# A change to a kernel

A Trainium2 kernel in raw Bass. Each change is traced through the code before it is run; then its result is given, and at the end why.

## The inputs

The reference program's inputs, by name, type and shape:

~~~text
x: float32 [625, 1024]
src: int32 [10625]
dst: int32 [10625]
edge_type_8: int32 [10625]
edge_weight: float32 [10625]
L0_gnn_W: float32 [1024, 1024]
L0_mix_Wq: float32 [1024, 1024]
L0_mix_Wk: float32 [1024, 1024]
L0_mix_Wv: float32 [1024, 1024]
L0_mix_proj: float32 [1024, 256]
L0_ffn_router_w: float32 [1024, 16]
L0_ffn_router_b: float32 [16]
L0_ffn_w_gate: float32 [16, 1024, 1408]
L0_ffn_w_up: float32 [16, 1024, 1408]
L0_ffn_w_down: float32 [16, 1408, 1024]
L0_ffn_sw_gate: float32 [1024, 1408]
L0_ffn_sw_up: float32 [1024, 1408]
L0_ffn_sw_down: float32 [1408, 1024]
L1_gnn_weight: float32 [8, 1024, 1024]
L1_gnn_root: float32 [1024, 1024]
L1_gnn_bias: float32 [1024]
L1_gnn_w_gate: float32 [2048, 1024]
L1_gnn_b_gate: float32 [1024]
L1_mix_Wqkv: float32 [1024, 3072]
L1_mix_bqkv: float32 [3072]
L1_mix_Wout: float32 [1024, 1024]
L1_mix_bout: float32 [1024]
L1_mix_omega: float32 [64, 256]
L1_ffn_w_router: float32 [1024, 8]
L1_ffn_w1: float32 [8, 1024, 64]
L1_ffn_w3: float32 [8, 1024, 64]
L1_ffn_w2: float32 [8, 64, 1024]
L1_ffn_ws1: float32 [1024, 64]
L1_ffn_ws3: float32 [1024, 64]
L1_ffn_ws2: float32 [64, 1024]
~~~

## The kernel

This version passes the check below. Parts that the changes do not touch are left out, as marked.

~~~python
import concourse.bass as bass
from concourse import mybir
ALU = mybir.AluOpType
ACT = mybir.ActivationFunctionType
F32 = mybir.dt.float32
F32R = mybir.dt.float32r
BF16 = mybir.dt.bfloat16
I32 = mybir.dt.int32
U32 = mybir.dt.uint32
U16 = mybir.dt.uint16
I16 = mybir.dt.int16
AX = mybir.AxisListType.X
N, D, T, TP = 625, 1024, 5, 125
NT, H = 628, 314
KD = D // 128
EC = 85
# ... lines 17 to 22 stand in the diff
FB = F0 // 128
NF1 = 5
EPS = 1e-5
SLAB = 212800
# ... lines 27 to 32 stand in the diff
    def __init__(self, nc, name, step=1):
        self.name, self.sem, self.step, self.n, self.at = name, nc.alloc_semaphore(name), step, 0, {}
    def up(self, *keys):
        self.n += self.step
        for k in keys:
            self.at[k] = self.n
        return self.sem, self.step
class Quiet:
# ... lines 41 to 45 left out
    def snap(self, *a, **k):
        return 0
# ... lines 48 to 50 left out
    def wait_ge(self, sig, *key):
        v = sig.n if not key else sig.at.get(key[0], 0) if self.counting else sig.at[key[0]]
        if v > self.had.get(sig.name, 0):
            self.e.wait_ge(sig.sem, v)
            self.had[sig.name] = v
class Banks:
    def __init__(self, nc):
        self.ps = nc.alloc_psum_tensor("ps", [128, 8, 512], F32)
# ... lines 59 to 61 left out
        self.next, self.held, self.group, self.need, self.outs = 0, set(), {}, {}, {}
        self.last = [None] * 8
    def count(self):
        n = [0] * 8
        for key, got in self.group.items():
# ... lines 67 to 71 left out
    def take(self, key, n=1, wide=1):
        got, at = [], self.next
# ... lines 74 to 82 left out
        self.next = at
# ... lines 84 to 87 left out
        self.group[key] = got
        return got
    def before(self, key, i=None):
        return self.need[key][i] if i is not None else [x for y in self.need[key] for x in y]
    def out(self, key, i=0, tag=None):
        self.outs.setdefault((key, i), []).append(tag)
        return self.emptied[self.group[key][i]].sem, 1
    def done(self, key, i=0, tag=None):
        return self.emptied[self.group[key][i]], (key, i, tag)
    def empty(self, key, i=0):
        return self.emptied[self.group[key][i]], ("all", key, i)
    def one(self, b, rows=128, a=0, n=512):
        return self.ps[0:rows, b, a:a + n]
    def two(self, b, rows=slice(0, 128)):
        return self.ps[rows, b:b + 2, 0:H]
# ... lines 103 to 107 left out
    def __init__(self, key, src, n, region, keep=None, pool=False, raw=None):
        self.key, self.src, self.n, self.region, self.keep, self.pool, self.raw = key, src, n, region, keep, pool, raw
class Weights:
    def __init__(self, m):
        self.m, self.all, self.of = m, [], {}
    def add(self, key, src, n, region, **how):
        self.of[key] = len(self.all)
        self.all.append(Chunk(key, src, n, region, **how))
    def place(self, raws, rings):
        for r in range(4):
            mine = [c for c in self.all if c.region == r]
            was, held, slot, i = {}, {}, 0, 0
# ... lines 120 to 133 left out
    def due(self, key, done, ahead=None):
        i = self.of[key]
        r = self.all[i].region
        end = min(i + (ahead or len(self.rings[r])), len(self.all))
# ... lines 138 to 142 left out
        self.nc, self.base, self.size = nc, (nc.sbuf_base + 31) // 32 * 32, size
        nc.alloc_sbuf_tensor("slab", [128, size // 4], F32)
    def at(self, name, off, n, dt=F32):
        assert off % 32 == 0 and off + n * (2 if dt in (BF16, U16, I16) else 4) <= self.size, (name, off, n)
        return self.nc.alloc_sbuf_tensor_at(name, [128, n], dt, offset=self.base + off)[:, :]
def mm(e, out, l, r, start, stop):
    return e.matmul(out, l, r, start=start, stop=stop, skip_group_check=True)
# ... lines 150 to 155 left out
def tt(e, out, x, y, op):
    return e.tensor_tensor(out, x, y, op)
def ts(e, out, x, s1, s2, op0, op1=None):
    return e.tensor_scalar(out, x, s1, s2, op0) if op1 is None else e.tensor_scalar(out, x, s1, s2, op0, op1)
def stt(e, out, x, s, y, op0, op1):
    return e.scalar_tensor_tensor(out=out, in0=x, scalar=s, in1=y, op0=op0, op1=op1)
def lo_of(e, lo, src, hi):
    return e.tensor_tensor(lo, src, hi.bitcast(F32), ALU.subtract)
def rows(ap, k):
    return ap.rearrange("p (t d) -> p t d", t=k)
def two(ap):
    return ap.rearrange("p (i n) -> p i n", i=2)
def W2(a, lo, hi, half):
    return a[lo * 128:hi * 128, half * 512:(half + 1) * 512].rearrange("(k p) c -> p k c", p=128)
class Program:
    def __init__(self, nc, a, out):
        self.nc, self.a, self.out = nc, a, out
# ... lines 173 to 179 stand in the diff
        self.ei = nc.dram_tensor("scr_ei", (E0 * C0 + 2 * N, D), F32).ap()
        self.eo = nc.dram_tensor("scr_eo", (E0 * C0, D), F32).ap()
        self.ps = Banks(nc)
# ... lines 183 to 185 left out
        for f0, n in self.width.items():
            for f in range(f0, f0 + n):
# ... lines 188 to 197 stand in the diff
        self.oR1 = o; o += 2 * 5120 * 4
        self.oR2 = o; o += 2 * 5024 * 4 + 64
# ... lines 200 to 205 left out
        def at(name, off, n, dt=F32):
            m[name] = M.at(name, off, n, dt)
        def pair(name, off, n):
            at(name + "_h", off, n, F32R)
            at(name + "_l", off + (n * 4 + 31) // 32 * 32, n, F32R)
        R1, R2, R3, U, W = self.oR1, self.oR2, self.oR3, self.oU, self.oW
# ... lines 212 to 229 left out
        pair("proj", U, 2048)
        pair("xk", R3, 2048)
        pair("g", R3, 2048)
        pair("gq", U, 2048)
        pair("kv0", R3, 2048)
        pair("kf", R3 + 16384, 1280)
# ... lines 236 to 253 stand in the diff
        at("y", R1, T * D)
        for i, n in enumerate(("s1", "s2")):
            pair(n, R1 + 20480 + i * 8000, 4 * S2)
            at(n, R1 + 20480 + i * 8000 + 4000, 4 * S2)
        pair("s5", R1 + 36480, 4 * TP)
# ... lines 259 to 262 left out
        places = {("B11", 0): W + 16384, ("B11", 1): W + 20480, ("T1", 0): W + 24576, ("T1", 1): W, ("T2", 0): W + 4096, ("T2", 1): W + 8192,
# ... lines 264 to 333 left out
        at("self", U + 7680, NF1 * 128)
        o = [self.oS]
        def small(name, n, dt=F32):
            at(name, o[0], n, dt)
            o[0] += (n * (2 if dt == BF16 else 4) + 31) // 32 * 32
# ... lines 339 to 345 stand in the diff
        small("ones", 128, F32R)
        small("trib", 128, BF16)
        small("oneb", 128, BF16)
# ... lines 349 to 353 left out
        B = o[0]
        small("et1", 1280)
# ... lines 356 to 366 stand in the diff
        S1 = o[0]
        for n in ("srcf", "dstf", "typf", "w", "bk", "blk"):
            small(n, EC)
        small("dat", EC * 4)
        small("gblk", NG)
# ... lines 372 to 404 left out
    def s(self, name):
        if name not in self.sigs:
            self.sigs[name] = Sig(self.nc, name)
        return self.sigs[name]
    def landed(self, name):
        name = "landed_" + RAWS.get(name, name)
        if name not in self.sigs:
            self.sigs[name] = Sig(self.nc, name, 16)
        return self.sigs[name]
    def weights(self):
        a, m = self.a, self.m
        W = self.W = Weights(m)
# ... lines 417 to 516 left out
        for sig in self.sigs.values():
# ... lines 518 to 576 left out
    def sync(self, e):
        q = Line(e, self.counting)
        a, m = self.a, self.m
        for i, n in enumerate(("src", "dst", "edge_type_8")):
            e.dma_start(m["ei"][0:TP, i * EC:(i + 1) * EC], a[n].rearrange("(p c) -> p c", p=TP)).then_inc(*self.landed(n).up(0))
        e.dma_start(m["cst"][:, 128:176], a["cst"][:, 128:176]).then_inc(*self.landed("cst").up(0))
        e.dma_start(m["w"][0:TP, :], a["edge_weight"].rearrange("(p c) -> p c", p=TP)).then_inc(*self.landed("edge_weight").up(0))
        e.dma_start(m["bcol"], a["bcol"]).then_inc(*self.landed("bcol").up(0))
# ... lines 585 to 591 stand in the diff
                    e.dma_start(rows(self.x, T)[i:j, t, :], a["x"][t * TP + i:t * TP + j, :]).then_inc(*self.landed(f"x{t}").up(0))
# ... lines 593 to 609 left out
            dst = c.at.rearrange("p (k c) -> p k c", k=c.src.shape[1]) if len(c.src.shape) == 3 else c.at
# ... lines 611 to 624 left out
    def a_high(self, q, key, ahead=None):
# ... lines 626 to 633 left out
        elif c.key in (("rw1", 0), ("zgate", 1, 0, 3)):
# ... lines 635 to 645 left out
    def v_low(self, q, key, ahead=None):
# ... lines 647 to 664 left out
    def t_pair(self, q, key):
        b, = self.ps.take(key, 1, 2)
        for emptied in self.ps.before(key):
            q.wait_ge(*emptied)
        return self.ps.halves(b)
    def t_trn(self, q, key, name="T"):
        outs = self.t_pair(q, key)
        hi, lo = self.t_chunk(q, key)
# ... lines 673 to 677 left out
        group = (name, *more, h)
# ... lines 679 to 689 left out
        group = (name, *more, h)
# ... lines 691 to 717 left out
        self.ps.held = set()
# ... lines 719 to 723 left out
    def v_add_x(self, q, group, h, stats=None):
# ... lines 725 to 735 left out
    def v_stats(self, q, L, t, c):
        o = self.m["st"][0:TP, t * 12 + c * 6:t * 12 + c * 6 + 6]
# ... lines 738 to 740 left out
    def v_aggregate(self, q, t):
# ... lines 742 to 748 stand in the diff
                q.wait_ge(self.landed("cst_all"), 0)
# ... lines 750 to 753 left out
        self.ps.held = set()
    def t_feature(self, q, n, o):
        e, m, ps = q.e, self.m, self.ps
# ... lines 757 to 762 left out
        hi, lo = self.t_chunk(q, (n, o))
# ... lines 764 to 768 left out
    def t_count(self, q, name, nb, scan):
        e, m, ps = q.e, self.m, self.ps
        tot = scan[0:TP, EC - 1:nb * EC:EC]
        b, = ps.take(("counts", name), 1)
        for emptied in ps.before(("counts", name)):
            q.wait_ge(*emptied)
        q.wait_ge(self.s("sorted"), (name, "scan"))
        q.wait_ge(self.s("sorted"), "trib")
        mm(e, ps.one(b, TP, 0, nb), m["trib"][0:TP, 0:TP], tot, True, True)
        mm(e, ps.one(b, TP, 64, nb), m["oneb"][0:TP, 0:TP], tot, True, True).then_inc(*self.s("sort_sums").up(name))
# ... lines 779 to 812 left out
    def v_features(self, q):
        e, m, S = q.e, self.m, self.s("sorted")
        srcf, dstf, typf, w_, bk, blk = (m[n][0:TP, :] for n in ("srcf", "dstf", "typf", "w", "bk", "blk"))
# ... lines 816 to 818 left out
        e.memset(m["zrow"], 0.0).then_inc(*self.s("row_of_zeros").up(0))
        q.wait_ge(self.landed("src"), 0)
        e.tensor_copy(srcf, m["ei"][0:TP, 0:EC]).then_inc(*S.up("srcf"))
        q.wait_ge(self.landed("dst"), 0)
        e.tensor_copy(dstf, m["ei"][0:TP, EC:2 * EC]).then_inc(*S.up("dstf"))
        q.wait_ge(self.landed("edge_type_8"), 0)
        e.tensor_copy(typf, m["ei"][0:TP, 2 * EC:]).then_inc(*S.up("typf"))
        q.wait_ge(S, "srcf")
        ts(e, blk, srcf, float(TP), None, ALU.is_ge).then_inc(*S.up())
# ... lines 828 to 852 stand in the diff
            for c in range(2):
                self.v_stats(q, 0, t, c)
            self.v_aggregate(q, t)
            if 0 < t < T - 1:
# ... lines 857 to 863 stand in the diff
           bucket.unsqueeze(1).to_broadcast([TP, nb, EC]), ALU.is_equal).then_inc(*self.s("sorted").up())
    def v_rank(self, q, name, a, b, soh, ssc):
        c = slice(a * EC, b * EC)
        q.wait_ge(self.s("sorted"))
        q.e.tensor_tensor_scan(self.m[ssc][0:TP, c], self.m["oneb"][0:TP, 0:1].to_broadcast([TP, (b - a) * EC]), self.m[soh][0:TP, c],
                               0.0, ALU.mult, ALU.add).then_inc(*self.s("sorted").up((name, "scan")))
    def v_ends(self, q, name, nb, size, scan):
        e, m, ps, S = q.e, self.m, self.ps, self.s("sorted")
        nch, end, base, n32, one, had = (m[n][0:TP, i:i + nb] for n, i in (("lg", 0), ("lg", nb), ("pr", 0), ("n32", 0), ("o1", 0), ("o2", 0)))
        group = ("counts", name)
        b = ps.group[group][0]
        before, total = ps.one(b, TP, 0, nb), ps.one(b, TP, 64, nb)
        own = m[scan][0:TP, EC - 1:nb * EC:EC]
        e.memset(one, 1.0).then_inc(*S.up())
        q.wait_ge(self.s("sort_sums"), name)
        e.tensor_copy(end, total).then_inc(*S.up())
        tt(e, had, before, own, ALU.add).then_inc(*S.up())
        q.wait_ge(S)
        e.tensor_copy(nch, end).then_inc(*S.up())
        e.tensor_copy(base, before).then_inc(*ps.out(group))
        q.wait_ge(S)
        q.wait_ge(*ps.done(group))
        tt(e, nch[:, 1:], end[:, 1:], end[:, 0:nb - 1], ALU.subtract).then_inc(*S.up())
        tt(e, base[:, 1:], base[:, 1:], had[:, 0:nb - 1], ALU.subtract).then_inc(*S.up())
        q.wait_ge(S)
        ts(e, nch, nch, 1.0, 1.0 / size, ALU.max, ALU.mult).then_inc(*S.up())
        q.wait_ge(S)
        ts(e, n32, nch, 0.5 - 0.5 / size, None, ALU.add).then_inc(*S.up())
        q.wait_ge(S)
        e.tensor_copy(nch, n32).then_inc(*S.up())
        q.wait_ge(S)
        e.tensor_tensor_scan(end, one, nch, 0.0, ALU.mult, ALU.add).then_inc(*S.up())
        q.wait_ge(S)
        tt(e, nch, end, nch, ALU.subtract).then_inc(*S.up())
        q.wait_ge(S)
        ts(e, nch, nch, float(size), -1.0, ALU.mult, ALU.add).then_inc(*S.up())
        q.wait_ge(S)
        tt(e, base, base, nch, ALU.add).then_inc(*S.up())
# ... lines 902 to 912 stand in the diff
        ts(e, off, at[0:1, :], float(unit), None, ALU.mult).then_inc(*S.up(key))
    def v_placed(self, q, name, a, b, base):
        e, m, S = q.e, self.m, self.s("sorted")
        soh, ssc, st = {"weighted": ("wsoh", "wssc", "wst"), "related": ("soh", "ssc", "st1")}[name]
        of = lambda n: m[n][0:TP, a * EC:b * EC].rearrange("p (b c) -> p b c", b=b - a)
        st = m[st][0:TP, 0:(b - a) * EC].rearrange("p (b c) -> p b c", b=b - a)
        q.wait_ge(S)
        tt(e, st, of(ssc), base[:, a:b].unsqueeze(2).to_broadcast([TP, b - a, EC]), ALU.add).then_inc(*S.up())
        q.wait_ge(S)
# ... lines 922 to 927 stand in the diff
        e, S = q.e, self.s("sorted")
        idx = idx[0:TP, :]
        q.wait_ge(S)
        ts(e, idx, pos, 1.0 / 128, 1.0 / 256 - 0.5, ALU.mult, ALU.add).then_inc(*S.up())
        q.wait_ge(S)
        e.tensor_copy(tmp, idx).then_inc(*S.up())
        q.wait_ge(S)
        stt(e, pos, tmp, -128.0, pos, ALU.mult, ALU.add).then_inc(*S.up())
        q.wait_ge(S)
        stt(e, pos, pos, float(nch), tmp, ALU.mult, ALU.add).then_inc(*S.up())
        q.wait_ge(S)
        e.tensor_copy(idx, pos).then_inc(*S.up(key))
    def v_sort(self, q, step):
        e, m, S = q.e, self.m, self.s("sorted")
        srcf, dstf, typf, bk, blk = (m[n][0:TP, :] for n in ("srcf", "dstf", "typf", "bk", "blk"))
        dat = m["dat2"][0:TP, :].rearrange("p (c f) -> p c f", f=4)
# ... lines 944 to 964 left out
        if step == 6:
            self.v_index(q, bk, blk, NW, m["idx"], "idx")
        if step == 7:
            self.v_groups(q, self.ends[0], m["gblk"][0:TP, :], m["goff"][0:1, :], D, "goff")
    def p_sort(self, q):
# ... lines 970 to 976 stand in the diff
        q.wait_ge(self.s("sorted"), "dat")
# ... lines 978 to 984 stand in the diff
        q.wait_ge(self.landed("no_edges"), 1)
        e.dma_start(m["se"], wedges).then_inc(*self.landed("sorted_edges").up(0))
    def p_scatter(self, q, part):
        q.wait_ge(self.s("sorted"), "goff")
        for c in range(part * 10, min(part * 10 + 10, EC)):
            to = bass.IndirectOffsetOnAxis(ap=self.m["idx"][0:TP, c:c + 1].bitcast(U32), axis=0)
            q.e.indirect_dma_start(self.d_edges, to, self.m["dat2"][0:TP, 4 * c:4 * c + 4], None).then_inc(*self.landed("edges").up(c))
# ... lines 992 to 1004 left out
    def t_turn_norm(self, q, L, t):
        e, ps = q.e, self.ps
        buf, _ = self.layernorm_of(L)
        key = ("ln", L, t)
# ... lines 1009 to 1054 left out
        ps = self.ps
# ... lines 1056 to 1062 left out
        S = self.s("deviation")
# ... lines 1064 to 1067 left out
        S = self.s("deviation")
# ... lines 1069 to 1086 left out
        key = ("ln", L, t)
# ... lines 1088 to 1128 left out
        m, ps = self.m, self.ps
# ... lines 1130 to 1140 left out
    def t_mix0(self, q):
        e, m, ps = q.e, self.m, self.ps
        S = self.s("mix0_sums")
# ... lines 1144 to 1159 left out
        for k in range(KD):
# ... lines 1161 to 1167 left out
            ins.then_inc(*S.up(("xk", k)))
        q.wait_ge(*ps.done("Wq", 3, "low"))
        for c in range(2):
            outs = self.t_pair(q, ("qf", c))
            for k in range(KD):
                w = slice(k * 256 + c * 128, k * 256 + (c + 1) * 128)
# ... lines 1174 to 1180 stand in the diff
        for k in range(KD):
            hi, lo = self.t_chunk(q, ("WvT", k))
            q.wait_ge(*ps.done(("xk", k), 0, "low"))
            for c in range(2):
                w = slice(k * 256 + c * 128, k * 256 + (c + 1) * 128)
# ... lines 1186 to 1191 stand in the diff
        q.wait_ge(self.s("sorted"), "ones")
        q.wait_ge(self.s("elu_low"), ("qf", 1, 1))
# ... lines 1194 to 1199 left out
    def t_num(self, q, h, t):
        m, ps = self.m, self.ps
        key = ("num", h, t)
        b, = ps.take(key, 1)
        for emptied in ps.before(key):
            q.wait_ge(*emptied)
        q.wait_ge(*ps.done("kv", 3, "low"))
        for c in range(2):
            w = slice(c * 1024 + h * 512, c * 1024 + (h + 1) * 512)
            ins = mm3(q.e, [ps.one(b, TP)], self.Tt(c, t, "qf"), [(m["kv0_h"][:, w], m["kv0_l"][:, w])], c == 0, c == 1)
        ins.then_inc(*self.s("mix0_sums").up(key))
# ... lines 1211 to 1213 left out
    def a_elu_exp(self, q, piece):
        group, h, _, x0, x1, hi, _ = piece
# ... lines 1216 to 1220 left out
    def a_elu_high(self, q, piece):
        group, h, _, x0, x1, hi, _ = piece
        q.wait_ge(*self.ps.done(group, 0, h))
        q.e.activation(hi, x1, ACT.Copy).then_inc(*self.s("elu_high").up((*group, h)))
    def a_mix0(self, q):
        e, m, ps = q.e, self.m, self.ps
# ... lines 1227 to 1234 left out
        for k in range(KD):
            q.wait_ge(self.s("mix0_sums"), ("xk", k))
            e.activation(m["xk_h"][:, k * 256:(k + 1) * 256], ps.one(ps.group["xk", k][0], 128, 0, 256), ACT.Copy).then_inc(*ps.out(("xk", k), 0, "high"))
        for piece in pieces[T:]:
            self.a_elu(q, piece)
        for h in range(2):
            for i in range(4):
                self.a_high(q, ("W0", h, i))
            for t in range(T):
                q.wait_ge(self.s("product"), ("W0", h, "t", t))
# ... lines 1245 to 1250 stand in the diff
        q.wait_ge(self.s("row_of_zeros"), 0)
        e.dma_start(self.ei[0:E0 * C0, :].rearrange("(p r) (c d) -> p (r c) d", p=112, d=128),
                    m["zrow"][0:112, :].unsqueeze(1).to_broadcast([112, 112, 128])).then_inc(*self.landed("no_tokens").up(0))
# ... lines 1254 to 1264 left out
        group, h, src, x0, x1, hi, lo = piece
        key = (*group, h)
# ... lines 1267 to 1275 left out
        e, ps = q.e, self.ps
        group, h, src, x0, x1, hi, lo = piece
        key = (*group, h)
# ... lines 1279 to 1283 left out
    def v_mix0(self, q):
        e, m, ps = q.e, self.m, self.ps
# ... lines 1286 to 1301 left out
        for h in range(2):
            for i in range(4):
                self.v_low(q, ("W0", h, i))
                self.v_sort(q, 4 * h + i)
            for t in range(T):
                hi, lo = self.spread(h, t)
                q.wait_ge(*ps.done(("W0", h), t, "high"))
# ... lines 1309 to 1335 stand in the diff
        q.wait_ge(self.s("mix0_sums"), key)
# ... lines 1337 to 1408 stand in the diff
            if t == T - 1:
                for s in range(3):
                    self.t_turn_norm(q, 1, s)
# ... lines 1412 to 1436 stand in the diff
                q.wait_ge(self.s("aggregated"), ("half", t, h))
# ... lines 1438 to 1447 left out
    def t_route(self, q, R, step):
        e, m, ps = q.e, self.m, self.ps
        if step == 0:
            key = (("rw", "rw1")[R], 0)
            outs = self.t_pair(q, key)
            both, _ = self.t_chunk(q, key)
# ... lines 1454 to 1501 left out
        e, m, ps, S = q.e, self.m, self.ps, self.s("routed")
# ... lines 1503 to 1514 left out
        both = m["lg2"][0:TP, :].rearrange("p (t e) -> p t e", t=T)
# ... lines 1516 to 1558 left out
        e, m, S = q.e, self.m, self.s("routed")
# ... lines 1560 to 1571 left out
        e, m, ps, S = q.e, self.m, self.ps, self.s("routed")
# ... lines 1573 to 1626 left out
        e, m, ps = q.e, self.m, self.ps
# ... lines 1628 to 1644 left out
        e, m, ps = q.e, self.m, self.ps
# ... lines 1646 to 1695 left out
        ps, xin = self.ps, self.m["xin"]
# ... lines 1697 to 1704 left out
        ps = self.ps
# ... lines 1706 to 1717 left out
        ps = self.ps
# ... lines 1719 to 1727 left out
        ps = self.ps
# ... lines 1729 to 1740 left out
        e, m, ps = q.e, self.m, self.ps
# ... lines 1742 to 1789 left out
        hi, _, src = self.entered(x, j)
# ... lines 1791 to 1797 left out
        hi, lo, src = self.entered(x, j)
# ... lines 1799 to 1805 left out
        hi, _, src = self.turned(x, j)
# ... lines 1807 to 1811 left out
        hi, lo, src = self.turned(x, j)
# ... lines 1813 to 1825 left out
        e, m, ps = q.e, self.m, self.ps
# ... lines 1827 to 1868 left out
        end = len(self.units)
# ... lines 1870 to 1880 left out
        m, ps = self.m, self.ps
# ... lines 1882 to 1934 left out
        m, ps = self.m, self.ps
# ... lines 1936 to 1939 left out
        key = ("sum", g)
# ... lines 1941 to 1956 left out
        off, to = m[f"go{c % 2}"], m[f"gs{c % NS}"]
# ... lines 1958 to 1964 left out
        q.e.activation(to, off, ACT.Relu, bias=m["sd"][:, 0:1], scale=-1.0).then_inc(*self.s("row_targets").up(c))
# ... lines 1966 to 1976 left out
        m, ps = self.m, self.ps
# ... lines 1978 to 2019 left out
        ps = self.ps
# ... lines 2021 to 2029 left out
        src = W2(self.a["rel"][r], 2 * i, 2 * i + 2, int(n[2]) - 1)
        q.e.dma_start(self.m[f"{n}_{j}"].rearrange("p (k c) -> p k c", k=2), src).then_inc(*self.landed(f"{n}_{j}").up(r))
    def s_blocks(self, q):
        for j, key in ((0, ("rel", 0, 1, 2)), (1, ("rel", 0, 1, 3))):
# ... lines 2034 to 2054 left out
        e, m, ps = q.e, self.m, self.ps
# ... lines 2056 to 2087 left out
        m, ps = self.m, self.ps
# ... lines 2089 to 2095 left out
        m, ps = self.m, self.ps
        key = ("k", p, s)
# ... lines 2098 to 2106 left out
        m, ps = self.m, self.ps
        key = ("q", p, s)
# ... lines 2109 to 2117 left out
        m, ps = self.m, self.ps
        key = ("kv", p, s)
# ... lines 2120 to 2131 left out
        ps = self.ps
        key = ("kw", p, s)
# ... lines 2134 to 2141 left out
        m, ps = self.m, self.ps
        key = ("out", p, s)
        outs = self.t_pair(q, key)
# ... lines 2145 to 2152 left out
        ps = self.ps
# ... lines 2154 to 2159 left out
        dst, et = ("kp" if kind == "k" else "qp") + str(s), m["et0" if kind == "k" else "et1"]
        return dst, (lambda z, c: z[0:rows_, c]), et
    def a_feature(self, q, kind, p, s):
        e, m, ps = q.e, self.m, self.ps
        dst, cut, et = self.feature_of(kind, p, s)
# ... lines 2165 to 2168 left out
        for i, (c, src) in enumerate(self.pieces(kind, p, s)):
# ... lines 2170 to 2173 left out
        m, ps = self.m, self.ps
        dst, cut, et = self.feature_of(kind, p, s)
# ... lines 2176 to 2181 left out
        e, m, ps = q.e, self.m, self.ps
# ... lines 2183 to 2185 left out
        A, B = slice(0, 64), slice(64, 128)
# ... lines 2187 to 2200 left out
        e, m, ps = q.e, self.m, self.ps
# ... lines 2202 to 2211 left out
        e, m, ps = q.e, self.m, self.ps
# ... lines 2213 to 2255 left out
        hi, lo = (self.m["va_" + j][0:TP, :].rearrange("p (t z c) -> p t z c", t=T, z=4)[:, ta:tb, 0:4:3, :] for j in "hl")
# ... lines 2257 to 2289 left out
        m, ps = self.m, self.ps
# ... lines 2291 to 2299 left out
        e, m, ps = q.e, self.m, self.ps
# ... lines 2301 to 2341 left out
        self.ps.next = 6
# ... lines 2343 to 2363 left out
        ps = self.ps
# ... lines 2365 to 2396 left out
        m, ps = self.m, self.ps
# ... lines 2398 to 2437 left out
        hi, src, _ = self.block(r, s)
# ... lines 2439 to 2449 left out
        hi, src, lo = self.block(r, s)
# ... lines 2451 to 2458 left out
        elif n in ("T1", "T2") and (n, j) != ("T1", 0):
# ... lines 2460 to 2476 left out
        ps = self.ps
# ... lines 2478 to 2481 left out
        g, tag, places = copies[s]
# ... lines 2483 to 2488 left out
        ps = self.ps
# ... lines 2490 to 2492 left out
        g, tag, had, step, places = sums[s]
# ... lines 2494 to 2562 left out
        S = self.s("edge_columns")
# ... lines 2564 to 2576 left out
        ps = self.ps
# ... lines 2578 to 2581 left out
        e, m, ps = q.e, self.m, self.ps
        S = self.s("counts")
# ... lines 2584 to 2618 left out
        S = self.s("mixed")
# ... lines 2620 to 2625 left out
        S = self.s("mixed")
# ... lines 2627 to 2629 left out
        S, z = self.s("mixed"), self.m["s5"].rearrange("p (k n) -> p k n", k=4)
# ... lines 2631 to 2648 left out
        for b, key, slot in self.blocks():
# ... lines 2650 to 2930 left out
    def v_weighted(self, q):
# ... lines 2932 to 2934 left out
        o1, o2 = (m[n][0:TP, 0:T * ne].rearrange("p (t e) -> p t e", t=T) for n in ("o1", "o2"))
# ... lines 2936 to 2941 left out
        stt(e, cwa[:, :, 0:8], pr, 2.0 / 3.0, o1, ALU.mult, ALU.mult).then_inc(*S.up((1, "cwa")))
def _arrays(i):
    import numpy as np
    f = {k: np.asarray(v) for k, v in i.items()}
    def cb(W):
        k, n = W.shape[0] // 128, W.shape[1] // 128
        return W.reshape(k, 128, n, 128).transpose(2, 1, 0, 3).reshape(n, 128, k * 128)
    def padc(W, n):
# ... lines 2950 to 2958 stand in the diff
        sel[c // 64, c] = 1.0
    sel[8, 576:640] = 1.0
    half = np.full((64, 256), -0.5, np.float32)
    om = f["L1_mix_omega"]
    om2 = np.concatenate([np.concatenate([om, half], axis=0), np.concatenate([half, om], axis=0)], axis=1)
# ... lines 2964 to 3001 left out
~~~

## The check

Each version is built for the chip and then run in the instruction-level simulator with its race detector on. The run must end, and the outputs must be finite and agree with the reference within bounds. A version can fail by a data race, a semaphore race, a deadlock, NaN or inf, wrong values, a read of memory that it has not written, or a refusal by the build. The simulator fills memory that was never written with NaN and refuses most reads of bytes that still belong to an earlier tile.

## Change 1, to the kernel above

~~~diff
--- before.py
+++ after.py
@@ -17,6 +17,7 @@
 NG, GC = 32, 3
 NW = NG * GC
 NCB = NW // 2
+NA, NB, NQ = 108, T * T, 36
 NR, NH, NS = 6, 3, 6
 SUM0, SUM1 = 14, 178
 E0, C0, F0 = 16, 98, 1408
@@ -27,6 +28,8 @@
 UPS = ((0, 512), (512, 1024), (1024, F0))
 STEPS = [(n, j) for n in ("B11", "T1", "T2") for j in range(2)] + [("B21", 0), ("T3", 0), ("T3", 1), ("B21", 1), ("B22", 0), ("B22", 1), ("T4", 0), ("T4", 1)]
 NSTEP = len(STEPS)
+NREG = 27
+FIRST = ((0, 0), (0, 0), (0, 5), (5, 10), (10, 15), (15, 20), (20, 26), (26, 32))
 S2 = 2 * TP
 RAWS = {f"wk{i}": f"raw{i}" for i in range(6)} | {n: f"raw{i}" for i, n in enumerate(("B12_0", "B12_1", "B22_0", "B22_1", "B21_0", "B21_1"))} | {"B11_0": "wr0", "B11_1": "wr1"}
 class Sig:
@@ -173,7 +176,7 @@
         self.memory(nc)
         m = self.m
         self.d_xn = nc.dram_tensor("scr_xn", (TP, T * D), F32).ap()
-        self.d_wedges = nc.dram_tensor("scr_wedges", (128 * NW, 4), F32).ap()
+        self.d_wedges = nc.dram_tensor("scr_wedges", (128 * NA, 4), F32).ap()
         self.d_edges = nc.dram_tensor("scr_edges", (128 * NW, 4), F32).ap()
         self.d_y = nc.dram_tensor("scr_y", (8 * N, D), F32).ap()
         self.d_inv = nc.dram_tensor("scr_inv", (N, 8), F32).ap()
@@ -188,10 +191,11 @@
                 self.units += [("gate", f0, f), ("up", f0, f)]
             self.units += [("down", f0, h) for h in range(2)]
         self.x = m["x"][0:TP, :]
-        self.ident, self.iota = m["cst"][:, 0:128], m["cst"][:, 128:128 + NT]
+        self.ident, self.iota = m["cst"][:, 0:128], m["cst"][:, 128:256]
         self.weights()
         self.summed_at = {SUM0 + c * (SUM1 - SUM0) // NW: c for c in range(NW)}
         self.regs = [nc.alloc_register(mybir.EngineType.DVE, f"adj{i}") for i in range(8)]
+        self.places = [nc.alloc_register(mybir.EngineType.PE, f"place{i}") for i in range(NREG)]
     def memory(self, nc):
         M = Memory(nc, SLAB)
         o = 0
@@ -236,18 +240,17 @@
         pair("qf", R3 + 26624, 1256)
         at("hx0", R3 + 36672, 320)
         at("hx1", R3 + 37952, 320)
-        at("Aw", R2, T * NT)
         pair("aw", R2 + 12576, 3140)
-        for i in range(14):
-            at(f"od{i}", U + i * 2528 if i < 5 else R2 + 12576 + (i - 5) * 2528, NT, F32R)
-        for i in range(12):
-            at(f"lc{i}", U + 16736 + i * 512 if i < 7 else R2 + 37696 + (i - 7) * 512, 128, BF16)
-        for i in range(4):
-            for j, n in enumerate(("lh", "ll")):
-                at(f"{n}{i}", U + 12640 + (2 * i + j) * 512, 128, F32R)
-        at("wsoh", R2, T * EC, BF16)
-        at("wssc", R2 + 864, T * EC, BF16)
-        at("wst", R2 + 2592, T * EC)
+        for i in range(NQ):
+            at(f"od{i}", R2 + i * 512, 128, F32R)
+            o = U + i * 1024 if i < 20 else R2 + 18432 + (i - 20) * 1024
+            at(f"lh{i}", o, 128, F32R)
+            at(f"ll{i}", o + 512, 128, F32R)
+        for i in range(24):
+            at(f"lc{i}", R3 + 16384 + i * 256, 128, BF16)
+        at("wsoh", R2, NB * EC, BF16)
+        at("wssc", R2 + 4256, NB * EC, BF16)
+        at("wst", R2 + 8512, NB * EC)
         at("soh", U, T * EC, BF16)
         at("ssc", U + 864, T * EC, BF16)
         at("st1", U + 2592, T * EC)
@@ -339,7 +342,8 @@
         def spair(name, n):
             small(name + "_h", n, F32R)
             small(name + "_l", n, F32R)
-        small("cst", 128 + NT)
+        small("cst", 256)
+        small("off", NA, I32)
         at("tri", R2 + 27232, 128)
         S0 = o[0]
         small("zrow", 128)
@@ -356,11 +360,10 @@
         at("row", B, 1024)
         at("bh1", B, 1024, F32R)
         at("rwp", B, 1024, F32R)
-        at("none", B, NW * 4)
-        at("se", B, NW * 4)
-        pair("sw", B + 1984, NW)
-        at("off", B + 2752, NG, I32)
-        at("n32", B + 2880, T, I32)
+        at("none", B, NA * 4)
+        at("se", B, NA * 4)
+        pair("sw", B + 1984, NA)
+        at("n32", B + 2880, NB, I32)
         at("widx", B + 3040, EC, I32)
         at("idx", B + 3392, EC, I32)
         at("dat2", B + 3744, EC * 4)
@@ -585,7 +588,7 @@
         e.dma_start(m["tri"], a["tri"]).then_inc(*self.landed("tri").up(0))
         for c in self.W.all:
             if c.key == ("Wk", 6):
-                for i, j in ((0, 128), (176, 128 + NT)):
+                for i, j in ((0, 128), (176, 256)):
                     e.dma_start(m["cst"][:, i:j], a["cst"][:, i:j]).then_inc(*self.landed("cst_all").up(0))
             for t in {("Wk", 2): (0, 1, 2), ("Wk", 3): (3,), ("Wk", 4): (4,)}.get(c.key, ()):
                 for i, j in shares(TP):
@@ -742,7 +745,7 @@
         q.wait_ge(self.s("stats"), self.stats_at)
         q.e.bn_aggr(self.m["mv"][0:TP, 2 * t:2 * t + 2], self.m["st"][0:TP, t * 12:(t + 1) * 12]).then_inc(*self.s("deviation").up())
     def t_features(self, q):
-        self.t_count(q, "weighted", T, self.m["wssc"])
+        self.t_count(q, "weighted", NB, self.m["wssc"])
         self.ps.held = set(self.ps.take("Wk", 4))
         for o in range(KD):
             for t in {6: (0,), 7: (1,)}.get(o, ()):
@@ -828,25 +831,32 @@
         for j in range(2, T):
             q.wait_ge(S)
             stt(e, blk, srcf, float(TP * j), blk, ALU.is_ge, ALU.add).then_inc(*S.up("blk"))
+        q.wait_ge(S, "dstf")
+        ts(e, bk, dstf, float(TP), None, ALU.is_ge).then_inc(*S.up())
+        for j in range(2, T):
+            q.wait_ge(S)
+            stt(e, bk, dstf, float(TP * j), bk, ALU.is_ge, ALU.add).then_inc(*S.up())
         dat = m["dat"][0:TP, :].rearrange("p (c f) -> p c f", f=4)
         q.wait_ge(S)
         stt(e, dat[:, :, 0], blk, -float(TP), srcf, ALU.mult, ALU.add)
-        e.tensor_copy(dat[:, :, 1], dstf)
+        stt(e, dat[:, :, 1], bk, -float(TP), dstf, ALU.mult, ALU.add).then_inc(*S.up())
+        q.wait_ge(S)
+        stt(e, bk, bk, float(T), blk, ALU.mult, ALU.add).then_inc(*S.up())
         q.wait_ge(self.landed("edge_weight"), 0)
         e.tensor_copy(dat[:, :, 2], w_)
         e.tensor_copy(dat[:, :, 3], typf).then_inc(*S.up("dat"))
         q.wait_ge(self.landed("cst"), 0)
-        self.v_buckets(q, T, blk, "wsoh")
-        self.v_rank(q, "weighted", 0, T, "wsoh", "wssc")
+        self.v_buckets(q, NB, bk, "wsoh")
+        self.v_rank(q, "weighted", 0, NB, "wsoh", "wssc")
         q.wait_ge(self.landed("tri"), 0)
         e.tensor_copy(m["trib"], m["tri"]).then_inc(*S.up("trib"))
         self.v_low(q, ("proj", 0))
         self.v_low(q, ("proj", 1))
         self.v_low(q, ("Wk", 0))
-        end, base = self.v_ends(q, "weighted", T, 128 * GC, "wssc")
-        self.v_placed(q, "weighted", 0, T, base)
-        self.v_positions(q, "weighted", T, bk)
-        self.v_index(q, bk, w_, NW, m["widx"], "widx")
+        end, base = self.v_ends(q, "weighted", NB, 128, "wssc")
+        self.v_placed(q, "weighted", 0, NB, base)
+        self.v_positions(q, "weighted", NB, bk)
+        self.v_index(q, bk, w_, NA, m["widx"], "widx")
         self.v_low(q, ("Wk", 1))
         for t in range(T):
             q.wait_ge(self.landed(f"x{t}"), 0)
@@ -857,7 +867,7 @@
                 self.v_low(q, ("Wk", t + 1))
         self.xd = self.s("stats"), self.stats_at
         self.v_layernorm0(q)
-        self.v_groups(q, end, m["o2"][0:1, 0:NG], m["off"][0:1, :], NT, "off")
+        self.v_groups(q, end, m["lg2"][0:1, 0:NA], m["off"][0:1, :], 128, "off")
     def v_buckets(self, q, nb, bucket, soh):
         q.wait_ge(self.s("sorted"))
         tt(q.e, self.m[soh][0:TP, :].rearrange("p (b c) -> p b c", b=nb), self.iota[0:TP, 0:nb].unsqueeze(2).to_broadcast([TP, nb, EC]),
@@ -902,11 +912,11 @@
         return end, base
     def v_groups(self, q, end, at, off, unit, key):
         e, S = q.e, self.s("sorted")
-        iota = self.iota[0:at.shape[0], 0:NG]
+        iota = self.iota[0:at.shape[0], 0:at.shape[1]]
         end = end[0:at.shape[0], :]
         q.wait_ge(S)
         ts(e, at, iota, end[:, 0:1], None, ALU.is_ge).then_inc(*S.up())
-        for b in range(1, T - 1):
+        for b in range(1, end.shape[1] - 1):
             q.wait_ge(S)
             stt(e, at, iota, end[:, b:b + 1], at, ALU.is_ge, ALU.add).then_inc(*S.up())
         q.wait_ge(S)
@@ -922,6 +932,13 @@
         tt(e, st, st, of(soh), ALU.mult).then_inc(*S.up())
     def v_positions(self, q, name, nb, pos):
         st = self.m[{"weighted": "wst", "related": "st1"}[name]][0:TP, 0:nb * EC]
+        S = self.s("sorted")
+        while nb > T:
+            n = nb // 2
+            q.wait_ge(S)
+            tt(q.e, st[:, 0:n * EC], st[:, 0:n * EC], st[:, (nb - n) * EC:nb * EC], ALU.add).then_inc(*S.up())
+            nb -= n
+        st = st[:, 0:nb * EC]
         q.wait_ge(self.s("sorted"))
         q.e.tensor_reduce(pos, st.rearrange("p (b c) -> p c b", b=nb), AX, ALU.add).then_inc(*self.s("sorted").up())
     def v_index(self, q, pos, tmp, nch, idx, key):
@@ -970,7 +987,7 @@
         e, m = q.e, self.m
         q.wait_ge(self.s("sorted"), "none")
         wedges = self.d_wedges.rearrange("(p c) f -> p (c f)", p=128)
-        e.dma_start(wedges, m["none"][:, 0:NW * 4]).then_inc(*self.landed("no_edges").up(0))
+        e.dma_start(wedges, m["none"]).then_inc(*self.landed("no_edges").up(0))
         self.p_low(q, ("proj", 1))
         self.p_low(q, ("Wk", 1))
         q.wait_ge(self.s("sorted"), "widx")
@@ -978,7 +995,7 @@
         q.wait_ge(self.landed("no_edges"), 0)
         for c in range(EC):
             if c == 30:
-                e.dma_start(self.d_edges.rearrange("(p c) f -> p (c f)", p=128), m["none"]).then_inc(*self.landed("no_edges").up(1))
+                e.dma_start(self.d_edges.rearrange("(p c) f -> p (c f)", p=128), m["none"][:, 0:NW * 4]).then_inc(*self.landed("no_edges").up(1))
             to = bass.IndirectOffsetOnAxis(ap=m["widx"][0:TP, c:c + 1].bitcast(U32), axis=0)
             e.indirect_dma_start(self.d_wedges, to, m["dat"][0:TP, 4 * c:4 * c + 4], None).then_inc(*self.landed("weighted_edges").up(c))
         q.wait_ge(self.landed("weighted_edges"), EC - 1)
@@ -1174,7 +1191,9 @@
                 ins = mm3(e, outs, (m["gq_h"][:, w], m["gq_l"][:, w]), self.Tk(k), k == 0, k == KD - 1)
             ins.then_inc(*S.up(("qf", c)))
         self.t_nat(q, "W0", 0, KD, self.Tt, last=lambda: self.t_count(q, "related", T, m["ssc"]))
+        ps.next = 7
         self.t_nat(q, "W0", 1, KD, self.Tt)
+        ps.next = 4
         bs = ps.take("kv", 4)
         for emptied in ps.before("kv"):
             q.wait_ge(*emptied)
@@ -1186,6 +1205,7 @@
                 R = [(hi[:, i * 512:(i + 1) * 512], lo[:, i * 512:(i + 1) * 512]) for i in range(2)]
                 ins = mm3(e, [ps.one(bs[2 * c]), ps.one(bs[2 * c + 1])], (m["xk_h"][:, w], m["xk_l"][:, w]), R, k == 0, k == KD - 1)
             ins.then_inc(*self.s("product").up(("WvT", k)))
+        ps.next = 0
         b, = ps.take("zs", 1)
         for emptied in ps.before("zs"):
             q.wait_ge(*emptied)
@@ -1245,6 +1265,7 @@
                 e.activation(self.spread(h, t)[0], ps.one(ps.group["W0", h][t], TP), ACT.Copy).then_inc(*ps.out(("W0", h), t, "high"))
         for k in range(KD):
             self.a_high(q, ("WvT", k))
+            self.a_adjacency(q, *FIRST[k])
         for i in range(4):
             q.wait_ge(self.s("product"), ("WvT", KD - 1))
             e.activation(m["kv0_h"][:, i * 512:(i + 1) * 512], ps.one(ps.group["kv"][i]), ACT.Copy).then_inc(*ps.out("kv", i, "high"))
@@ -1309,27 +1330,19 @@
                 lo_of(e, lo, ps.one(ps.group["W0", h][t], TP), hi).then_inc(*ps.out(("W0", h), t, "low"))
         for k in range(KD):
             self.v_low(q, ("WvT", k))
-            if k < T:
-                q.wait_ge(self.s("product"), ("W0", 1, 3))
-                e.memset(m["Aw"][0:TP, k * NT:(k + 1) * NT], 0.0).then_inc(*self.s("zeros").up("Aw"))
-        se = m["se"].rearrange("p (c f) -> p c f", f=4)
-        q.wait_ge(self.landed("sorted_edges"), 0)
-        e.tensor_copy(m["sw_h"], se[:, :, 2]).then_inc(*self.s("edge_weights").up("high"))
-        q.wait_ge(self.s("edge_weights"), "high")
-        lo_of(e, m["sw_l"], se[:, :, 2], m["sw_h"]).then_inc(*self.s("edge_weights").up("low"))
-        for c in range(7):
-            self.v_targets(q, c)
-        for i in range(4):
-            c = slice(i * 512, (i + 1) * 512)
-            q.wait_ge(*ps.done("kv", i, "high"))
-            lo_of(e, m["kv0_l"][:, c], ps.one(ps.group["kv"][i]), m["kv0_h"][:, c]).then_inc(*ps.out("kv", i, "low"))
+            if k == 1:
+                self.v_edge_weights(q)
+            for c in range(*FIRST[k]):
+                self.v_targets(q, c)
         nrm = m["nrm"][0:TP, :]
         q.wait_ge(self.s("mix0_sums"), "zs")
         ts(e, nrm, ps.one(ps.group["zs"][0], TP, 0, 500)[:, 0:500:100], 1e-8, None, ALU.add).then_inc(*ps.out("zs"))
         q.wait_ge(*ps.done("zs"))
         e.reciprocal(nrm, nrm).then_inc(*self.s("over_sum").up(0))
-        for c in range(7, 14):
-            self.v_targets(q, c)
+        for i in range(4):
+            c = slice(i * 512, (i + 1) * 512)
+            q.wait_ge(*ps.done("kv", i, "high"))
+            lo_of(e, m["kv0_l"][:, c], ps.one(ps.group["kv"][i]), m["kv0_h"][:, c]).then_inc(*ps.out("kv", i, "low"))
     def v_num(self, q, h, t):
         c = slice(t * D + h * 512, t * D + (h + 1) * 512)
         key = ("num", h, t)
@@ -1337,72 +1350,98 @@
         q.wait_ge(self.s("over_sum"), 0)
         stt(q.e, self.x[:, c], self.ps.one(self.ps.group[key][0], TP), self.m["nrm"][0:TP, t:t + 1], self.x[:, c], ALU.mult, ALU.add).then_inc(*self.ps.out(key))
         self.xd = self.ps.done(key)
+    def by_itself(self, c):
+        return c % 3 == 2
+    def t_zero(self, q, b):
+        for sig, key in self.zeroed_over[b]:
+            q.wait_ge(sig, key)
+        q.wait_ge(self.s("row_of_zeros"), 0)
+        for i in range(2):
+            mm(q.e, self.ps.one(b, TP, i * 256, 256), self.m["oneb"][0:1, 0:TP], self.m["zrow"][0:1, :].bitcast(BF16), True, True)
     def t_adjacency(self, q):
         e, m, ps = q.e, self.m, self.ps
-        for g in range(NG):
-            outs = self.t_pair(q, ("weight", g))
-            for c in range(g * GC, (g + 1) * GC):
-                od = m[f"od{c % 14}"]
-                q.wait_ge(self.s("targets"), c)
-                for j, n in enumerate(("lh", "ll")):
+        self.zeroed_over = [[x for x in (ps.last[b],) if x] for b in range(7)]
+        for b in range(7):
+            ps.last[b] = (self.s("A_low"), b)
+        ps.held = set(range(7))
+        A = ps.ps[0:TP].rearrange("p b n -> p (b n)")
+        for c in range(NA):
+            if c % NREG == 0:
+                q.wait_ge(self.s("sorted"), "off")
+                e.reg_load(self.places, m["off"][0:1, c:c + NREG])
+            if c % 4 == 0 and c < 28:
+                self.t_zero(q, c // 4)
+            q.wait_ge(self.s("targets"), c)
+            to = A[:, bass.ds(e.snap(self.places[c % NREG], min_val=0, max_val=(NB - 1) * 128), TP + 1)]
+            for j, n in enumerate(("lh", "ll")):
+                if not self.by_itself(c):
                     q.wait_ge(self.s("sources_weighted"), (("high", "low")[j], c))
-                    for h in range(2):
-                        ins = mm(e, outs[h][0:TP], m[f"{n}{c % 4}"][:, 0:TP], od[:, h * H:(h + 1) * H], c == g * GC and j == 0, c == g * GC + GC - 1 and j == 1)
-                ins.then_inc(*self.s("chunk").up(c))
-            if g % 2 == 0 and g < 4 * T - 4:
-                self.t_num(q, g // 2 // T, g // 2 % T)
-        for t in range(3, T):
-            self.t_num(q, 1, t)
-    def a_adjacency(self, q):
-        e, m, ps = q.e, self.m, self.ps
-        for c in range(NW):
-            lc, lh, ll = m[f"lc{c % 12}"], m[f"lh{c % 4}"], m[f"ll{c % 4}"]
+                ins = mm(e, to, m[f"{n}{c % NQ}"][:, 0:TP], m[f"od{c % NQ}"][:, 0:TP + 1], False, j == 1)
+            ins.then_inc(*self.s("chunk").up(c))
+            if c % 12 == 11 and c // 12 < 8:
+                self.t_num(q, c // 12 // T, c // 12 % T)
+        self.t_num(q, 1, 3)
+        ps.held, ps.next = set(), 0
+        self.t_num(q, 1, 4)
+    def a_adjacency(self, q, a=32, b=NA):
+        e, m = q.e, self.m
+        for c in range(a, b):
+            if self.by_itself(c):
+                continue
+            lc, lh, ll = m[f"lc{self.unweighted(c) % 24}"], m[f"lh{c % NQ}"], m[f"ll{c % NQ}"]
             q.wait_ge(self.s("sources"), c)
             q.wait_ge(self.s("edge_weights"), "low")
-            if c < 4:
-                q.wait_ge(self.s("sorted"), "goff")
-            else:
-                q.wait_ge(self.s("chunk"), c - 4)
+            q.wait_ge(self.s("product"), ("W0", 1, 3))
+            if c >= NQ:
+                q.wait_ge(self.s("chunk"), c - NQ)
             e.activation(lh, lc, ACT.Copy, scale=m["sw_h"][:, c:c + 1].bitcast(F32)).then_inc(*self.s("sources_weighted").up(("high", c)))
             e.activation(ll, lc, ACT.Copy, scale=m["sw_l"][:, c:c + 1].bitcast(F32)).then_inc(*self.s("sources_weighted").up(("low", c)))
+    def unweighted(self, c):
+        return c // 3 * 2 + c % 3
+    def v_edge_weights(self, q):
+        e, m = q.e, self.m
+        se = m["se"].rearrange("p (c f) -> p c f", f=4)
+        q.wait_ge(self.landed("sorted_edges"), 0)
+        e.tensor_copy(m["sw_h"], se[:, :, 2]).then_inc(*self.s("edge_weights").up("high"))
+        q.wait_ge(self.s("edge_weights"), "high")
+        lo_of(e, m["sw_l"], se[:, :, 2], m["sw_h"]).then_inc(*self.s("edge_weights").up("low"))
     def v_targets(self, q, c):
-        if c < 14:
-            q.wait_ge(self.s("sorted"), "idx")
+        m = self.m
+        if c < NQ:
             q.wait_ge(self.s("product"), ("W0", 1, 3))
         else:
-            q.wait_ge(self.s("chunk"), c - 14)
-        ts(q.e, self.m[f"od{c % 14}"], self.iota, self.m["se"][:, 4 * c + 1:4 * c + 2], None, ALU.is_equal).then_inc(*self.s("targets").up(c))
+            q.wait_ge(self.s("chunk"), c - NQ)
+        src, dst = (m["se"][:, 4 * c + i:4 * c + i + 1] for i in range(2))
+        if self.by_itself(c):
+            q.wait_ge(self.s("edge_weights"), "low")
+            for n, w in (("lh", "sw_h"), ("ll", "sw_l")):
+                ts(q.e, m[f"{n}{c % NQ}"], self.iota, src, m[w][:, c:c + 1].bitcast(F32), ALU.is_equal, ALU.mult)
+        ts(q.e, m[f"od{c % NQ}"], self.iota, dst, None, ALU.is_equal).then_inc(*self.s("targets").up(c))
     def v_adjacency(self, q):
-        e, m, ps, regs = q.e, self.m, self.ps, self.regs
-        for g in range(NG):
-            if g % 2 and g < 4 * T - 4:
-                self.v_num(q, g // 2 // T, g // 2 % T)
-            for c in range(g * GC + 14, min(g * GC + 17, NW)):
+        for g in range(NA // 12):
+            for c in range(32 + 12 * g, min(44 + 12 * g, NA)):
+                if g and c == 32 + 12 * g + 6 and g < 9:
+                    self.v_num(q, (g - 1) // T, (g - 1) % T)
                 self.v_targets(q, c)
-            if g % 8 == 0:
-                q.wait_ge(self.s("sorted"), "off")
-                e.reg_load(regs, m["off"][0:1, g:g + 8])
-            q.wait_ge(self.s("chunk"), g * GC + GC - 1)
-            if g:
-                q.wait_ge(*ps.done(("weight", g - 1)))
-            else:
-                q.wait_ge(self.s("zeros"), "Aw")
-            v = e.snap(regs[g % 8], min_val=0, max_val=(T - 1) * NT)
-            o = two(m["Aw"][0:TP, bass.ds(v, NT)])
-            tt(e, o, ps.two(ps.group["weight", g][0], slice(0, TP)), o, ALU.add).then_inc(*ps.out(("weight", g)))
+            if 44 + 12 * g > NA and g and 32 + 12 * g + 6 >= NA:
+                self.v_num(q, (g - 1) // T, (g - 1) % T)
     def p_adjacency(self, q):
         e, m = q.e, self.m
         se = m["se"].rearrange("p (c f) -> p c f", f=4)
         q.wait_ge(self.landed("sorted_edges"), 0)
-        q.wait_ge(self.s("sorted"), "idx")
-        for c in range(NW):
-            if c > 11:
-                q.wait_ge(self.s("sources_weighted"), ("low", c - 12))
-            elif c > 6:
-                q.wait_ge(self.s("product"), ("W0", 1, 3))
-            e.tensor_scalar(m[f"lc{c % 12}"], self.iota[:, 0:128], se[:, c, 0:1], None, ALU.is_equal).then_inc(*self.s("sources").up(c))
-    def by_targets(self, n, t):
-        return self.m[n][0:TP, :].rearrange("p (s n) -> p s n", s=T)[:, :, t * TP:(t + 1) * TP]
+        q.wait_ge(self.s("mix0_sums"), ("xk", KD - 1))
+        for c in range(NA):
+            if self.by_itself(c):
+                continue
+            u = self.unweighted(c)
+            if u > 23:
+                b = next(x for x in range(NA) if not self.by_itself(x) and self.unweighted(x) == u - 24)
+                q.wait_ge(self.s("sources_weighted"), ("low", b))
+            e.tensor_scalar(m[f"lc{u % 24}"], self.iota, se[:, c, 0:1], None, ALU.is_equal).then_inc(*self.s("sources").up(c))
+    def summed_weights(self, b):
+        n = min(4, NB - 4 * b)
+        of = lambda z: z.rearrange("p (u n) -> p u n", u=n)
+        return tuple(of(self.m["aw_" + i][0:TP, b * 4 * TP:(b * 4 + n) * TP]) for i in "hl") + (of(self.ps.one(b, TP, 0, n * 128))[:, :, 0:TP],)
     def t_spread(self, q):
         e, m, ps = q.e, self.m, self.ps
         for t in range(T):
@@ -1412,25 +1451,27 @@
             bs = ps.take(("agg", t), 2)
             for emptied in ps.before(("agg", t)):
                 q.wait_ge(*emptied)
-            q.wait_ge(self.s("A_low"), t)
+            q.wait_ge(self.s("A_low"), (5 * t + 4) // 4)
             for h in range(2):
                 for s in range(T):
-                    c = slice(s * NT + t * TP, s * NT + (t + 1) * TP)
+                    c = slice((t * T + s) * TP, (t * T + s + 1) * TP)
                     ins = mm3(e, [ps.one(bs[h], TP)], (m["aw_h"][0:TP, c], m["aw_l"][0:TP, c]), [self.spread(h, s)], s == 0, s == T - 1)
                 ins.then_inc(*self.s("aggregated").up(("half", t, h), *((t,) if h else ())))
     def a_spread(self, q):
         e, m = q.e, self.m
-        for t in range(T):
-            q.wait_ge(*self.ps.done(("weight", NG - 1)))
-            e.activation(self.by_targets("aw_h", t), self.by_targets("Aw", t), ACT.Copy).then_inc(*self.s("A_high").up(t))
+        for b in range(7):
+            hi, _, src = self.summed_weights(b)
+            q.wait_ge(self.s("chunk"), NA - 1)
+            e.activation(hi, src, ACT.Copy).then_inc(*self.s("A_high").up(b))
         self.a_high(q, ("om", 0))
     def v_spread(self, q):
         e, m, ps = q.e, self.m, self.ps
-        for t in range(T):
-            q.wait_ge(self.s("A_high"), t)
-            lo_of(e, self.by_targets("aw_l", t), self.by_targets("Aw", t), self.by_targets("aw_h", t)).then_inc(*self.s("A_low").up(t))
-            if t in (1, 2):
-                self.v_num(q, 1, t + 2)
+        for b in range(7):
+            hi, lo, src = self.summed_weights(b)
+            q.wait_ge(self.s("A_high"), b)
+            lo_of(e, lo, src, hi).then_inc(*self.s("A_low").up(b))
+            if b in (2, 4):
+                self.v_num(q, 1, 3 + b // 4)
         for t in range(T):
             for h in range(2):
                 c = slice(t * D + h * 512, t * D + (h + 1) * 512)
@@ -2950,9 +2991,9 @@
         return np.concatenate([W, np.zeros((W.shape[0], n - W.shape[1]), W.dtype)], axis=1)
     def twice(W):
         return cb(padc(np.concatenate([padc(W, 16), W], axis=1), 128))[0]
-    cst = np.zeros((128, 128 + NT), np.float32)
+    cst = np.zeros((128, 256), np.float32)
     cst[:, 0:128] = np.eye(128)
-    cst[:, 128:128 + NT] = np.arange(NT)[None, :]
+    cst[:, 128:256] = np.arange(128)[None, :]
     tri = np.triu(np.ones((128, 128), np.float32), 1)
     sel = np.zeros((128, NF1 * 128), np.float32)
     for c in range(8 * 64):
~~~

### Trace

1. Hunks in order.
- Constants: `NA`=108, `NB`=25, `NQ`=36, `NREG`=27, `FIRST`.
- `d_wedges` grows to 128·108 rows, `iota` is 128 wide, 27 PE registers are added.
- Memory: `Aw` is gone; 36 slots of `od`, `lh`, `ll`; 24 `lc` at R3+16384; larger `wsoh`, `wssc`, `wst`; `cst` 256 wide; `off` moves out of B; `none`, `se`, `sw`, `n32` grow.
- `sync`: shorter `cst_all` DMA.
- Sort: bucket = dst block·5 + src block, 25 buckets of 128-edge chunks; `v_groups` and `v_positions` generalised.
- `p_sort`: DMA slices swapped.
- `t_mix0`: `ps.next` = 7, 4, 0.
- `a_mix0`, `v_mix0`: chunks 0–31 prepared inside the WvT loop; `zs` before the `kv` lows.
- Adjacency: sums accumulate in PSUM banks 0–6 at register offsets.
- Spread: `aw` filled from those banks, waits `A_high`, `A_low` per bank.
- Host `cst` shrinks.

2. Do 108 chunks suffice? There are 125·85 = 10625 edges; 10625/128 is just over 83, and 25 buckets add under one chunk each, so at most 108. The rounding constant 0.5−0.5/128 under round-to-nearest gives count 1 → 0.504 → 1, 128 → 1.496 → 1, 129 → 1.504 → 2. `ALU.max` with 1.0 gives every bucket at least one chunk. The bf16 scan reaches at most 85 per partition, which is exact.

3. Layout in bytes. `wsoh` 0–4250, `wssc` 4256–8506, `wst` 8512–17012, all below `tri` at 27232. In B: `se` ends 1728, `sw_h` 1984–2416, `sw_l` 2432–2864, `n32` 2880–2980, `widx` starts 3040. `od` covers R2 0–18432, `lh`/`ll` 20–35 end at 34816, inside R2's 40256. Slots 0–19 end at U+20480, 160 bytes past the old last use. The size of U, the sizes of `lg` (50 columns needed) and `lg2` (108 needed), the writer of `none` and other early tenants of R2 are in lines left out. The small area loses 2000 bytes of `cst` and gains 448.

4. Sort arithmetic. `bk` is built behind `q.wait_ge(S, "dstf")`; `dat[:, :, 1]` reads it and a `q.wait_ge(S)` precedes the in-place `bk*5 + blk`. The halving loop: 25 → add blocks 13–24 onto 0–11, 13 left; add 7–12 onto 0–5, 7 left; add 4–6 onto 0–2, 4 left; then the reduce. Source and destination never overlap, every block is counted once. `v_index` with `NA` gives row (pos mod 128)·108 + chunk, matching `(p c)`.

5. Is `iota` landed for `v_groups`? It now reads `cst` columns 128–235, while `landed("cst")` covers 128–175. The rest arrives on `cst_all`, awaited by TensorE in `t_features`. The call follows `v_layernorm0`, whose waits are left out, so the printed lines neither show a race nor close it. `v_buckets` reads 128–152 only, which is covered.

6. Zeroing. `zrow[0:1, :]` bitcast to bf16 is 256 columns; two `start=True` matmuls write zeros over the bank. The Trainium skill, "PSUM — Partial Sum Buffer", states that a first matmul clears the bits of the whole bank on the quadrants that it writes and leaves the data. So columns 0–255 hold zero with clear bits and are overwritten on first use, columns 256–511 hold zero with set bits and accumulate; both give the same sum. Is a bank zeroed before first use and never after? Chunk c has bucket ≤ c by step 2, hence bank ≤ c//4, and `t_zero(c // 4)` is issued at c = 0, 4, …, 24 before that chunk. No earlier chunk can have reached bank b, as c < 4b gives bucket < 4b. The same page says matmuls start and complete in program order. Offsets are multiples of 128 up to 3072 with 126 columns, always inside one bank.

7. Bank hand-over. W0 half 1 takes 7, 0, 1, 2, 3; `kv` 4–7; `zs` 0. `zeroed_over` holds `ps.last[b]` before it is replaced, so bank 0 waits for the `zs` read and bank 4 (c = 16) for the `kv` evacuation. VectorE reaches those after targets 0–31, none of which waits on `chunk` (c < 36). With 0–6 held, `num` uses bank 7. `num(1,4)` takes bank 0, whose `last` is now `A_low` 0. The body of `take` is left out.

8. Cycles. TensorE issues `num` i after chunk 12i+11, i = 0…7. VectorE: g = 1…5 run `v_num(g−1)` at c = 38+12g (50 … 98); g = 6 has c = 104–107, then 116 > 108 and 110 ≥ 108 gives number 5; g = 7, 8 give 6, 7. Eight in all. `num` 1 (after chunk 23) needs `v_num` 0, reached after target 49, which needs chunk 13: no cycle. `v_spread` supplies (1,3) at b = 2 and (1,4) at b = 4. ScalarE's early chunks need `edge_weights` low, raised after `v_low(WvT,1)`, and `sources` up to c = 31, u = 21 ≤ 23, so GpSimd does not wait back. GpSimd's program order is left out.

9. Removed waits. `goff` and `idx` guarded U, where `soh`, `ssc`, `st1` live. ScalarE still waits `edge_weights` low, raised by VectorE after sort step 7, whose instructions each stand behind `q.wait_ge(S)`. TensorE's reads of `gq` and `ssc` are issued before the last W0 products, and both writers wait `("W0", 1, 3)`. `lc` (R3+16384–22528) overlays `kf`; GpSimd waits `("xk", KD - 1)`. Later readers of `kf` are not printed; `kv0` ends at 16384 and `qf` starts at 26624.

10. Slot reuse. c = 36 rewrites slot 0 behind `chunk` 0 on both engines; c = 107 slot 35 behind `chunk` 71. `lc` at u = 24 (c = 36) waits `sources_weighted` low of c = 0. For c mod 3 = 2, `lh` and `ll` precede the `od` write that raises `targets` on the same FIFO queue; both pointer scalars are fp32, and one instruction requires that the two share a dtype. `aw` overlays `od` and `lh`, written only after `chunk` 107.

11. Layout of the result. The matmul gives [src, dst] at bucket t·5+s. `summed_weights` stores bucket u at column 125u (bank 6: one bucket, ending 3125 ≤ 3140); `t_spread` reads `(t * T + s) * TP`. Waits (5t+4)//4 = 1, 2, 3, 4, 6 cover buckets 4, 9, 14, 19, 24. ScalarE reads bank b before `A_high` b lets VectorE in, so the two never share a bank.

12. Registers. Loads at c = 0, 27, 54, 81 cover 108 entries of `off`, behind `sorted` "off". Whether a matmul output may sit at a register offset, or one load may fill 27 registers, the Trainium skill does not say.

13. Weighing. No printed line leads to a failure. Open points, by order of meeting: a build refusal over step 12 or an unseen size, then the `iota` read of step 5, then GpSimd's order. All rest on unseen lines. The riskiest new access is the start-less matmul into banks 0–6, closed by `self.t_zero(q, c // 4)` with its `zeroed_over` waits. The version is expected to pass.

Verdict before the run: it passes the check (chance of passing: 62 in 100).

### Result

The version passed the check. It also gave the right result on a Trainium2 chip.

## Why change 1 passed

A near version failed with a data race:

~~~text
PsumBankConflict: PSUM bank conflict (core 0): DVE READ(ps) and the earlier Activation READ(ps) both use PSUM bank 1, partitions 0-31, and nothing orders them: the earlier instruction is Activation instruction #252 and engine DVE is only synchronized with Activation instructions through #251.
Prior Instruction I-16428 : ACT Activation out=[dt.float32r@aw_h_108_set+125:[[3140, 125], [628, 5], [1, 125]]] in=[dt.float32@ps_set+640:[[4096, 125], [128, 5], [1, 125]], 0, 1, 0] func=ActivationFunctionType.Copy  update:S[A_high]++1
[cut]
~~~

From that version to this one (the hunks that bear on the fault; one other is left out):

~~~diff
--- before.py
+++ after.py
@@ -1440,9 +1439,8 @@
                 q.wait_ge(self.s("sources_weighted"), ("low", b))
             e.tensor_scalar(m[f"lc{u % 24}"], self.iota, se[:, c, 0:1], None, ALU.is_equal).then_inc(*self.s("sources").up(c))
-    def by_targets(self, n, t):
-        return self.m[n][0:TP, :].rearrange("p (s n) -> p s n", s=T)[:, :, t * TP:(t + 1) * TP]
-    def summed_weights(self, t):
-        A = self.ps.ps[0:TP].rearrange("p b n -> p (b n)")
-        return A[:, t * T * 128:(t + 1) * T * 128].rearrange("p (s n) -> p s n", s=T)[:, :, 0:TP]
+    def summed_weights(self, b):
+        n = min(4, NB - 4 * b)
+        of = lambda z: z.rearrange("p (u n) -> p u n", u=n)
+        return tuple(of(self.m["aw_" + i][0:TP, b * 4 * TP:(b * 4 + n) * TP]) for i in "hl") + (of(self.ps.one(b, TP, 0, n * 128))[:, :, 0:TP],)
     def t_spread(self, q):
         e, m, ps = q.e, self.m, self.ps
@@ -1454,23 +1452,25 @@
             for emptied in ps.before(("agg", t)):
                 q.wait_ge(*emptied)
-            q.wait_ge(self.s("A_low"), t)
+            q.wait_ge(self.s("A_low"), (5 * t + 4) // 4)
             for h in range(2):
                 for s in range(T):
-                    c = slice(s * NT + t * TP, s * NT + (t + 1) * TP)
+                    c = slice((t * T + s) * TP, (t * T + s + 1) * TP)
                     ins = mm3(e, [ps.one(bs[h], TP)], (m["aw_h"][0:TP, c], m["aw_l"][0:TP, c]), [self.spread(h, s)], s == 0, s == T - 1)
                 ins.then_inc(*self.s("aggregated").up(("half", t, h), *((t,) if h else ())))
     def a_spread(self, q):
         e, m = q.e, self.m
-        for t in range(T):
+        for b in range(7):
+            hi, _, src = self.summed_weights(b)
             q.wait_ge(self.s("chunk"), NA - 1)
-            e.activation(self.by_targets("aw_h", t), self.summed_weights(t), ACT.Copy).then_inc(*self.s("A_high").up(t))
+            e.activation(hi, src, ACT.Copy).then_inc(*self.s("A_high").up(b))
         self.a_high(q, ("om", 0))
     def v_spread(self, q):
         e, m, ps = q.e, self.m, self.ps
-        for t in range(T):
-            q.wait_ge(self.s("A_high"), t)
-            lo_of(e, self.by_targets("aw_l", t), self.summed_weights(t), self.by_targets("aw_h", t)).then_inc(*self.s("A_low").up(t))
-            if t in (1, 2):
-                self.v_num(q, 1, t + 2)
+        for b in range(7):
+            hi, lo, src = self.summed_weights(b)
+            q.wait_ge(self.s("A_high"), b)
+            lo_of(e, lo, src, hi).then_inc(*self.s("A_low").up(b))
+            if b in (2, 4):
+                self.v_num(q, 1, 3 + b // 4)
         for t in range(T):
             for h in range(2):
~~~

The riskiest place is the evacuation of the summed weights from PSUM banks 0–6 by two engines. The Trainium skill, "PSUM — Partial Sum Buffer", states that two engines on one bank and quadrant at once collide, reads against reads and disjoint columns included, so the guard must go by bank. The message applies the same rule.

Here `summed_weights(b)` cuts by bank: `self.ps.one(b, TP, 0, n * 128)`, four buckets of 128 columns, one in bank 6. ScalarE reads bank b once and raises `A_high` b; VectorE reads it behind `q.wait_ge(self.s("A_high"), b)`, while ScalarE has moved on to another bank.

The near version cut by target tile, `A[:, t * T * 128:(t + 1) * T * 128]`, 640 columns. Piece 0 covers columns 0–639 (banks 0, 1), piece 1 covers 640–1279 (banks 1, 2). The message's activation reads `ps_set+640`, piece 1, instruction #252. The VectorE read is synchronised only through #251, so it is likely `lo_of` of piece 0 behind `A_high` 0, touching bank 1 at other columns. In the earlier kernel the same wait sufficed because both engines read `Aw` in SBUF.

The new `aw` order `(t * T + s) * TP` and the wait `(5 * t + 4) // 4` follow from the cut by bank. The chip run of this version was right; the near version on a chip: not run.

The trace in hindsight. The forecast was right. Step 11 closed the near version's fault: ScalarE reads bank b before `A_high` b admits VectorE; waits 1, 2, 3, 4, 6 recount correctly. Step 13 ranked the start-less matmul as riskiest instead; step 6 closed that soundly. Three counts in the trace are wrong, though no conclusion changes with them. In step 3 the old `lc6` began at U+19808 and held 256 bytes, so slots 0–19 end 416 bytes past the last old use printed, not 160, and with the rounding to 32 bytes `cst` frees 2016 bytes, not 2000. In step 2 an empty bucket adds a whole chunk, not under one; the bound still holds, as 24 empty buckets and one of 84 chunks make 108. Step 12 rested on build rules, not on unseen lines as step 13 says; steps 3, 5, 7, 8 and 9 rested on left-out lines: sizes of U, `lg`, `lg2`, the `iota` read in `v_groups`, `take`, GpSimd's order, readers of `kf`. The pass settles these for the check: the build accepted the register-offset matmul output and the 27-register load, no race was reported on `iota`, nothing deadlocked. The chip run gave right values.

To carry over. When an accumulator moves from SBUF into PSUM and two engines evacuate it piece by piece, check that each piece covers whole 512-column banks or that the wait covers every piece sharing a bank; disjoint columns and read-only access do not avoid the conflict.
